# A change to a kernel

A Trainium2 kernel in raw Bass. Each change is traced through the code before it is run; then its result is given, and at the end why.

## The inputs

From the reference program:

~~~python
kernel_name = 'mk_perceiver_d1_seqx_r4_199f71'
~~~

The reference program's inputs, by name, type and shape:

~~~text
x: float32 [32, 64, 512]
ctx_2048: float32 [32, 256, 512]
mask_BxS2_bk0: bool [32, 256]
L0_attn_wq_a_w: float32 [384, 512]
L0_attn_wq_a_b: float32 [384]
L0_attn_q_norm_w: float32 [384]
L0_attn_wq_b_w: float32 [3072, 384]
L0_attn_wq_b_b: float32 [3072]
L0_attn_wkv_a_w: float32 [192, 512]
L0_attn_wkv_a_b: float32 [192]
L0_attn_kv_norm_w: float32 [128]
L0_attn_wkv_b_w: float32 [4096, 128]
L0_attn_wo_w: float32 [512, 2048]
L0_attn_wo_b: float32 [512]
L0_ffn_gate_w: float32 [512, 8]
L0_ffn_up_w: float32 [512, 2048]
L0_ffn_down_w: float32 [2048, 512]
L0_ffn_expert_weight: float32 [512, 512]
L0_ffn_ln_gamma: float32 [512]
L0_ffn_ln_beta: float32 [512]
~~~

## The kernel

This version passes the check below. Parts that the changes do not touch are left out, as marked.

~~~python
from contextlib import ExitStack
import concourse.bass as bass
from concourse import mybir
F32 = mybir.dt.float32
F32R = mybir.dt.float32r
BF16 = mybir.dt.bfloat16
U8 = mybir.dt.uint8
U16 = mybir.dt.uint16
ALU = mybir.AluOpType
ACT = mybir.ActivationFunctionType
AX_X = mybir.AxisListType.X
P = 128
BATCH, SEQ, HID, CTX = 32, 64, 512, 256
TOK = BATCH * SEQ
PAIRS = TOK // P
KH = HID // P
HEADS, QLR, KVLR, NOPE, ROPE, VD = 16, 384, 128, 128, 64, 128
KQ = QLR // P
QKD = NOPE + ROPE
ZW = QLR + KVLR + ROPE
# ... lines 21 to 24 left out
BIG = 1e30
# ... lines 26 to 30 left out
def bcast_rows(ap, rows=P):
# ... lines 32 to 38 left out
def room(shape, dt=F32):
    n = BYTES[dt]
    for d in shape[1:]:
        n *= d
    return -(-n // 32) * 32
class Area:
    def __init__(self, nc, stage, at, end):
        self.nc, self.stage, self.at, self.end = nc, stage, at, end
    def __call__(self, name, shape, dt=F32):
        t = self.nc.alloc_sbuf_tensor_at(self.stage + "_" + name, shape, dt, offset=self.at)
        self.at += room(shape, dt)
        assert self.at <= self.end, (name, self.at, self.end)
        return t
    def pair(self, name, shape):
        return self(name + "_hi", shape, F32R), self(name + "_lo", shape, F32R)
# ... lines 54 to 56 left out
class Memory:
    def __init__(self, nc):
        def at(name, shape, offset, dt=F32):
            return nc.alloc_sbuf_tensor_at("m_" + name, shape, dt, offset=offset)
        low = -(-nc.sbuf_base // 64) * 64
        base, top = low + 7168, 229344
        self.low = Area(nc, "m", low, base)
        end = top - 2176
# ... lines 65 to 71 stand in the diff
        half = room([P, HEADS * P])
        wq, wvo = room([P, KQ, WQ_COLS]), room([P, HEADS, HID])
        self.raw = at("raw", [P, RAW_A + RAW_B], base)
        self.keys_raw = self.raw[:, 0:HEADS * P].rearrange("p (h c) -> p h c", h=HEADS)
# ... lines 76 to 85 stand in the diff
        self.x_tiles = tail - OVER_X * tile
        ctx = tail + (PAIRS - OVER_X) * tile
        self.loads = Area(nc, "m", tail, ctx)
# ... lines 89 to 93 left out
        self.after = (a, end)
# ... lines 95 to 101 left out
        quad, part, z_in = 4 * tile, KH // 2 * room([P, 4 * P]), room([P, 4, ZW + ROPE])
        self.x2 = [over("x2_0", [P, 4, HID], tail), over("x2_1", [P, 4, HID], a)]
# ... lines 104 to 116 left out
        assert start + slots + 2 * tile + quad <= end
        at_lo = base + 2 * half + up
        xnT_lo = over("xnT_lo", [P, 2, (ctx + up - at_lo) // 4], at_lo, F32R)
        self.xnT = (xnT_hi, xnT_lo[:, :, 0:part // 4].rearrange("p a (k n) -> p a k n", k=KH // 2))
        free = Area(nc, "f", low + 3 * tile, base)
        self.stats, self.mv = ([free(f"{name}{n}", [P, 4, width]) for n in range(2)] for name, width in (("stats", 6), ("mv", 2)))
        self.ve, self.rstd = ([free(f"{name}{n}", [P, 4]) for n in range(2)] for name in ("ve", "rstd"))
        self.top, self.scale = free("top", [P, 4, 8]), free("scale", [P, 4])
class Banks:
    def __init__(self, nc, ctx):
        (self.turn0, self.free, self.score, self.prob, self.turn1, self.read, self.z0, self.z1) = (
            ctx.enter_context(nc.psum_tensor("b_" + n, [P, 512], F32))
            for n in "turn0 free score prob turn1 read z0 z1".split())
        self.ring = [self.turn0, self.free, self.score, self.prob]
def stage_x(nc, ctx, A, scratch, mem, banks, w):
    sb, pair = mem.rest, mem.rest.pair
    x_all = nc.alloc_sbuf_tensor_at("x_x_all", [P, PAIRS, HID], F32, offset=mem.x_tiles)
    RING = 4
# ... lines 135 to 144 left out
    probs = sb("probs", [P, CTX])
    pT = sb("pT", [P, CTX // P, P])
# ... lines 147 to 154 left out
    cos, sin = small[:, 0:ROPE], small[:, ROPE:2 * ROPE]
# ... lines 156 to 160 left out
    shift = [sb("shift0", [P, 1]), sb("shift1", [P, 1])]
# ... lines 162 to 178 left out
    x1_t = scratch["x1"].rearrange("(t p) d -> t p d", p=P)
    z_t = scratch["z"].rearrange("(t p) d -> t p d", p=P)
# ... lines 181 to 183 left out
    ZH = ZW // 2
# ... lines 185 to 256 left out
        return dict(store_z=store_z, store_x1=store_x1)
# ... lines 258 to 264 left out
        g.affine_select(out=ident[:], in_=ident[:], compare_op=ALU.not_equal, fill=1.0, base=0,
                        pattern=[[-1, P]], channel_multiplier=1).then_inc(s["consts"], 1)
# ... lines 267 to 281 left out
        def rotate(p, par):
            k, h = zb[:, par, QLR + KVLR:ZW], ROPE // 2
            pool.wait_ge(s["small_loaded"], 16)
            pool.wait_ge(s["z_rope"], p)
            pool.wait_ge(s["z_biased"], 2 * (p + 1))
            g.tensor_tensor(rope_tmp[:, 0, :], k, cos, ALU.mult).then_inc(s["z_parts"], 1)
            g.tensor_tensor(rope_tmp[:, 1, 0:h], k[:, h:ROPE], sin[:, 0:h], ALU.mult).then_inc(s["z_parts"], 1)
            g.tensor_tensor(rope_tmp[:, 1, h:ROPE], k[:, 0:h], sin[:, h:ROPE], ALU.mult).then_inc(s["z_parts"], 1)
            pool.wait_ge(s[f"z_stored{par}"], 8 * (p - par))
            pool.wait_ge(s["z_parts"], 3 * (p + 1))
            g.tensor_tensor(zbuf[:, par, QLR + KVLR:ZW], rope_tmp[:, 0, :], rope_tmp[:, 1, :], ALU.add).then_inc(s["z_rope"], 1)
# ... lines 293 to 306 left out
        return dict(latent_rstd=latent_rstd, rstd_of=rstd_of, rotate=rotate)
# ... lines 308 to 363 left out
        return dict(turned_probs=turned_probs, turned1_hi=turned1_hi, squares=squares, scale_q=scale_q,
                    norm1=lambda p: norm(1, p, xn1, x_all[:, p]))
# ... lines 366 to 369 left out
        def split(lo, src, hi, done):
            v.tensor_tensor(lo, src, hi.bitcast(F32), ALU.subtract).then_inc(done, 1)
# ... lines 372 to 404 left out
            v.tensor_reduce(negmax[:], b_score[:, 0:CTX], AX_X, ALU.max, negate=True).then_inc(s["maxed"], 1)
# ... lines 406 to 454 left out
        return dict(turned1_lo=turned1_lo, latent_var=latent_var, residual=residual,
                    latent_kv=latent_kv, bias=bias)
    def tensor(pe):
        t = nc.tensor
        def turn(dst, src, n=KH):
            for k in range(n):
                last = t.transpose(dst[:, P * k:P * k + P], src[:, P * k:P * k + P], ident[:])
            return last
# ... lines 463 to 498 left out
        def read(p):
# ... lines 500 to 503 left out
            for c in range(chunks):
                for b in range(2):
                    rows = slice(SEQ * b, SEQ * b + SEQ)
                    mm = t.matmul(b_read[rows], pT[:, c, rows], ctx_in[:, p % RING, chunks * b + c],
# ... lines 508 to 529 left out
        return dict(read=read, project=project, turn1=turn1)
# ... lines 531 to 536 left out
    return dict(sync=sync, gpsimd=gpsimd, scalar=scalar, vector=vector, tensor=tensor,
                tiles_stored=tiles_stored, over=over, s=s)
def stage_m(nc, ctx, A, scratch, mem, banks, w, x):
    NP_COLS = HEADS * NOPE
    T4 = 4
    TT = T4 * P
    GROUPS = PAIRS // T4
# ... lines 544 to 550 stand in the diff
    q_bias, rope_bias, ident, causal = mem.q_bias, mem.rope_bias, mem.ident, mem.causal
    load, low, sb = mem.loads, mem.low, Area(nc, "m", *mem.after)
# ... lines 553 to 583 stand in the diff
            slot(0, n, n)
        with eng.Fori(1, GROUPS - 1) as g:
            for n in range(UNITS):
# ... lines 587 to 589 left out
    def runs(g, n, lag=0):
        if not isinstance(g, int):
            return True
        u = UNITS * g + n - lag
# ... lines 594 to 599 stand in the diff
            sp.dma_start(sin[:], A["rope_sin_turned"]).then_inc(s["tables"], 16)
            sp.dma_start(wo_b[:], bcast_rows(A["L0_attn_wo_b"])).then_inc(s["tables"], 16)
        def first_z():
            for par in range(2):
                sp.wait_ge(x["s"][f"z_stored{par}"], 32)
# ... lines 605 to 611 stand in the diff
                sp.wait_ge(s["qpe_done"], 2 * u + m)
                for quad in range(4):
# ... lines 614 to 620 stand in the diff
                sp.wait_ge(s["kv_lo"], g + 1)
# ... lines 622 to 624 left out
                else:
# ... lines 626 to 632 stand in the diff
            slots(sp, lambda g, n, u: slot(g, n, u, z_read))
        return dict(load_tables=load_tables, first_z=first_z, groups=groups, swap=swap, store_x2=store_x2)
    def gpsimd(pool):
# ... lines 636 to 669 stand in the diff
            act.wait_ge(s["zq_turned"], T4 * g + j + 1)
            act.wait_ge(s["q_made"], 4 * UNITS * g)
            act.wait_ge(s["rope_made"], 2 * UNITS * g)
            a.copy(zT_hi[:, :, P * j:P * j + P],
                   b_r[j % 2][:, 0:KQ * P].rearrange("p (k n) -> p k n", k=KQ)).then_inc(s["zq_hi"], 1)
        def keys(g, half, bank):
            act.wait_ge(s[f"k_turned{half}"], g + 1)
            act.wait_ge(s["scored"], UNITS * g)
# ... lines 678 to 684 stand in the diff
            act.wait_ge(s["q_made"], 4 * u + h + 1)
            act.wait_ge(s["scored"], u)
# ... lines 687 to 708 stand in the diff
                exp(u - 1)
            for h in range(HU):
                q_part(n, u, h)
# ... lines 712 to 722 stand in the diff
            if n == 3 and has_next(g):
# ... lines 724 to 732 left out
        return dict(latent=latent, keys=keys, exp=exp,
                    groups=lambda values_hi: slots(act, lambda g, n, u: slot(g, n, u, values_hi)), q_part=q_part,
                    probs=probs, out=out)
    def vector(dve):
        v = nc.vector
        def split(lo, src, hi, done):
            v.tensor_tensor(lo, src, hi.bitcast(F32), ALU.subtract).then_inc(done, 1)
# ... lines 740 to 743 left out
        def values(g):
            dve.wait_ge(s["kv_hi"], g + 1)
# ... lines 746 to 797 stand in the diff
                if runs(g, n, 2):
# ... lines 799 to 809 stand in the diff
            if n == 3 and has_next(g):
                latent(g + 1, 0)
# ... lines 812 to 819 stand in the diff
            add(2)
# ... lines 821 to 823 left out
            add(3)
            if head and u >= UNITS * GROUPS - 3:
# ... lines 826 to 832 stand in the diff
                values(g)
            rotate((n + 1) % UNITS, u + 1, 0)
        def groups(values_lo, first_var):
            rotate(0, 0, 0)
# ... lines 837 to 845 stand in the diff
            for k in range(n):
# ... lines 847 to 853 stand in the diff
                pe.wait_ge(s["zq_lo"], T4 * g + j - 1)
            turn(b_r[j % 2], lambda k: z_in[:, j, P * k:P * k + P], KQ).then_inc(s["zq_turned"], 1)
        def turn_keys(g, half, bank):
            if not (isinstance(g, int) and g == 0):
                pe.wait_ge(s["x2_done"], T4 * (UNITS * g - 2))
            for k in range(2):
                last = turn(bank[:, 2 * P * k:2 * P * (k + 1)],
                            lambda j: z_in[:, 2 * half + j, P * (KQ + k):P * (KQ + k + 1)], 2)
            last.then_inc(s[f"k_turned{half}"], 1)
        def rope_half(g, n, u, m):
            if n == 0:
                pe.wait_ge(s["zq_lo"], T4 * (g + 1))
            if not (isinstance(u, int) and u < 2):
                pe.wait_ge(s["oT_lo"], 4 * (u - 2) + m + 1)
            elif u == 1:
                pe.wait_ge(s["by_cos"], m + 1)
            first = NP_COLS + PE_COLS * n + P * m
            cols = slice(first, first + P)
# ... lines 872 to 881 stand in the diff
                    if isinstance(u, int) and u == 0:
                        pe.wait_ge(s["k_done"], h + 1)
                    if not (isinstance(u, int) and u < 2):
                        pe.wait_ge(s["oT_lo"], 4 * (u - 2) + 2 + h + 1)
                    elif u == 1:
                        pe.wait_ge(s["q_done"], 2 + h + 1)
                else:
                    pe.wait_ge(s["q_done"], 4 * u + h - 1)
                cols = slice(NOPE * (HU * n + h), NOPE * (HU * n + h) + NOPE)
                for k in range(KQ):
# ... lines 892 to 943 stand in the diff
                return (g, n - lag) if n >= lag else (g - 1, n - lag + UNITS)
            def project_tile(i):
                if runs(g, n, 2):
                    project(before(2)[1], u - 2, i)
            head = isinstance(u, int)
# ... lines 949 to 959 left out
# ... lines 960 to 967 stand in the diff
# ... lines 968 to 972 left out
# ... lines 973 to 995 stand in the diff
# ... lines 996 to 1001 left out
        self.nc, self.A, self.mem, self.banks = nc, A, mem, banks
# ... lines 1003 to 1006 left out
    def bank(self, f):
# ... lines 1008 to 1047 left out
        self.nc.vector.tensor_copy(self.mem.rope_bias[:], self.banks.free[:, VECTORS:VECTORS + HP]).then_inc(self.s["cols"], 1)
        self.nc.vector.tensor_copy(self.vec_cols[:], self.banks.free[:, 0:VECTORS]).then_inc(self.s["cols"], 1)
    def tensor(self, pe):
        t, s, mem = self.nc.tensor, self.s, self.mem
# ... lines 1052 to 1071 left out
        return dict(fill_keys=fill_keys, fill_values=fill_values)
    def scalar(self, act):
        a, s, mem = self.nc.scalar, self.s, self.mem
# ... lines 1075 to 1082 left out
        return dict(keys_hi=keys_hi, values_hi=values_hi)
    def vector(self, dve):
        v, s, mem = self.nc.vector, self.s, self.mem
# ... lines 1086 to 1097 left out
        return dict(keys_lo=keys_lo, bias=bias, values_lo=values_lo)
    def gpsimd(self, pool):
        g, s, mem = self.nc.gpsimd, self.s, self.mem
# ... lines 1101 to 1113 left out
        return dict(rope_scaled=rope_scaled, rope_hi=rope_hi, rope_lo=rope_lo)
def stage_f(nc, ctx, A, scratch, out, mem, banks, m):
    T4 = 4
    TT = T4 * P
    GROUPS = PAIRS // T4
    LAST = GROUPS - 1
    HALF = HID // 2
# ... lines 1121 to 1123 left out
    def sem_set(names):
        return {n: ctx.enter_context(nc.semaphore("f_" + n)) for n in names.split()}
# ... lines 1126 to 1128 left out
    x2, xn, h, y, gamma, beta = mem.x2, mem.xn, mem.h, mem.y, mem.gamma, mem.beta
# ... lines 1130 to 1132 left out
    stats, mv, ve, rstd, top, scale = mem.stats, mem.mv, mem.ve, mem.rstd, mem.top, mem.scale
# ... lines 1134 to 1147 left out
    x2_t = scratch["x2"].rearrange("(g j p) d -> g p j d", j=T4, p=P)
# ... lines 1149 to 1171 left out
    def sync(sp):
        def load_x2(g):
            sp.dma_start(x2[g % 2][:], x2_t[g]).then_inc(s[f"x2_loaded{g % 2}"], 16)
        def load_weights(c):
            if ORDER[c] == "ex":
                sp.wait_ge(m["s"]["pv"], m["ALL"])
            if ORDER[c].startswith("down"):
                sp.wait_ge(m["s"]["projected"], 4 * (m["ALL"] - DOWN_CHUNKS + int(ORDER[c][4:]) + 1))
            if c >= FLIGHT:
                sp.wait_ge(w_loaded[c % FLIGHT], loaded_after[c - FLIGHT])
            for dst, src in chunks[c][3]:
                sp.dma_start(dst, src).then_inc(w_loaded[c % FLIGHT], 16)
        def load_small():
# ... lines 1185 to 1191 stand in the diff
                sp.wait_ge(s["out_done"], T4 * (g + 1))
                sp.dma_start(out_t[g], x2[g % 2][:]).then_inc(s[f"out_stored{g % 2}"], 16)
                if g + 2 < GROUPS:
# ... lines 1195 to 1201 left out
        return dict(load_x2=load_x2, load_weights=load_weights, load_small=load_small, second_x2=second_x2, groups=groups)
# ... lines 1203 to 1241 left out
        return dict(rsqrt=rsqrt, groups=groups)
# ... lines 1243 to 1268 left out
        def weigh(g, j):
            act.wait_ge(s["sum2"], T4 * g + j + 1)
            if g:
                act.wait_ge(s["out_done"], T4 * g)
            a.activation(y[j][:, 0:HALF], b_e[:, NEXP:NEXP + HALF], ACT.Copy, scale=scale[:, j:j + 1]).then_inc(s["weighted"], 1)
            a.activation(y[j][:, HALF:], b_g[:, 0:HALF], ACT.Copy, scale=scale[:, j:j + 1]).then_inc(s["weighted"], 1)
# ... lines 1275 to 1288 left out
        return dict(round_weights=round_weights, turned=turned, relu=relu, h_round=h_round, chunk=chunk, tail=tail, groups=groups)
# ... lines 1290 to 1372 left out
        return dict(first_var=first_var, norm0=norm0, split_weights=split_weights, turned=turned, square=square,
                    chunk=chunk, tail=tail, groups=groups)
    def tensor(pe):
        t = nc.tensor
        def turn(g, j):
            pe.wait_ge(s["norm0"], T4 * g + j + 1)
            if g and j < 2:
                pe.wait_ge(s["weighted"], 2 * T4 * g)
            elif j:
                pe.wait_ge(s["xT_lo"], T4 * g + j - 1 if g else 1)
            for k in range(KH):
                last = t.transpose(bank_t(g, j)[:, P * k:P * k + P], xn[:, P * k:P * k + P], ident[:])
            last.then_inc(s["turned"], 1)
# ... lines 1386 to 1449 left out
        return dict(turn=turn, up=up, chunk=chunk, tail=tail, groups=groups)
    return dict(s=s, sync=sync, gpsimd=gpsimd, scalar=scalar, vector=vector, tensor=tensor, CHUNKS=CHUNKS)
def program(nc, A, scratch, out):
    with ExitStack() as ctx:
        mem, banks = Memory(nc), Banks(nc, ctx)
        weights = Weights(nc, ctx, A, mem, banks)
        X = stage_x(nc, ctx, A, scratch, mem, banks, weights)
        M = stage_m(nc, ctx, A, scratch, mem, banks, weights, X)
        F = stage_f(nc, ctx, A, scratch, out, mem, banks, M)
        L = PAIRS - 1
        G, U = PAIRS // 4 - 1, HEADS * PAIRS // 16 - 1
# ... lines 1461 to 1488 left out
        def _(pool):
# ... lines 1490 to 1504 left out
            x["rotate"](L, L % 2)
# ... lines 1506 to 1514 stand in the diff
        def _(act):
            x, w, m = X["scalar"](act), weights.scalar(act), M["scalar"](act)
# ... lines 1517 to 1584 left out
        def _(dve):
# ... lines 1586 to 1624 left out
            m["groups"](w["values_lo"], lambda j: f["first_var"](0, j))
            m["shift"](U - 1)
            dve.wait_ge(M["s"]["x1_biased"], PAIRS)
# ... lines 1628 to 1633 stand in the diff
            f["turned"](0, 1)
            f["norm0"](0, 2)
            m["residual"](G, U - 2, 1)
# ... lines 1637 to 1639 left out
            m["residual"](G, U - 2, 2)
            f["turned"](0, 3)
# ... lines 1642 to 1648 stand in the diff
            m["shift"](U)
            m["residual"](G, U - 1, 1)
# ... lines 1651 to 1659 stand in the diff
            m["out"](U, 0)
# ... lines 1661 to 1672 left out
        def _(pe):
# ... lines 1674 to 1704 left out
            pe.wait_ge(weights.s["lo"], weights.FILLS - weights.LATE)
# ... lines 1706 to 1737 stand in the diff
            for c in range(3, 16):
# ... lines 1739 to 1743 left out
def rope_tables():
# ... lines 1745 to 1747 left out
    cos, sin = np.cos(f).astype(np.float32), np.sin(f).astype(np.float32)
    return np.concatenate([cos, cos], 1), np.concatenate([-sin, sin], 1)
# ... lines 1750 to 1756 stand in the diff
    rows = np.zeros((BATCH, TOK), np.uint16)
    rows[np.arange(TOK) // SEQ, np.arange(TOK)] = one
    return rows
def laid_out(inputs):
# ... lines 1761 to 1766 left out
    rows = np.concatenate([inputs["L0_attn_wq_a_b"], inputs["L0_attn_wkv_a_b"], inputs["L0_attn_kv_norm_w"]])
    return {
        "small": np.concatenate([np.concatenate([np.concatenate(rope_tables(), 1)] * 2, 0), np.tile(rows, (P, 1))], 1),
# ... lines 1770 to 1780 left out
def kernel(**inputs):
# ... lines 1782 to 1786 left out
    arrays.update((name, np.ascontiguousarray(a)) for name, a in laid_out(inputs).items())
    arrays["picks"] = picks()
    arrays["rope_cos_turned"], arrays["rope_sin_turned"] = rope_tables_turned()
    A = {n: nc.dram_tensor(n + "_dram", a.shape, mybir.dt.from_np(a.dtype), kind="ExternalInput").ap()
         for n, a in arrays.items()}
    out = nc.dram_tensor("out_dram", (BATCH, SEQ, HID), F32, kind="ExternalOutput").ap()
    scratch = {n: nc.dram_tensor(n + "_scratch", shape, F32, kind="Internal").ap()
               for n, shape in (("x1", (TOK, HID)), ("z", (TOK, ZW)), ("x2", (TOK, HID)))}
# ... lines 1795 to 1797 left out
~~~

## The check

Each version is built for the chip and then run in the instruction-level simulator with its race detector on. The run must end, and the outputs must be finite and agree with the reference within bounds. A version can fail by a data race, a semaphore race, a deadlock, NaN or inf, wrong values, a read of memory that it has not written, or a refusal by the build. The simulator fills memory that was never written with NaN and refuses most reads of bytes that still belong to an earlier tile. The race detector takes semaphore waits and drains, with what follows from them, as order. Queue order serves between TensorE's matmuls and transposes, except in the row-tile case below; on another engine it does not order a compute instruction's write after an earlier compute instruction's read, whatever the distance. It also counts as data races, when nothing orders them, two engines on one PSUM bank and 32-partition quadrant, reads included; two matmuls from different row tiles of one tiling mode into one bank and quadrant; and two Pool instructions in which different Q7 cores both read or both write the same 16 partitions, the cores being counted from each operand's start partition. A wait on an engine's compute instruction covers its earlier compute instructions. Most reads of SBUF or PSUM bytes last written under another tensor's name are refused, padding included.

## Change 1, to the kernel above

~~~diff
--- before.py
+++ after.py
@@ -65,7 +65,7 @@
         kept = Area(nc, "m", end, top)
         self.vec_rows, self.vec_cols = kept("vec_rows", [VECTORS + HP, P]), kept("vec_cols", [P, VECTORS])
         self.ident = kept("ident", [P, P])
-        self.causal = kept("causal", [P, SEQ])
+        self.causal = kept("causal", [P, HEADS // 4 * 32])
         self.q_bias, self.rope_bias = kept("q_bias", [P, HEADS]), kept("rope_bias", [P, HP])
         self.neg_half, self.eps = kept("neg_half", [P, 4]), kept("eps", [P, 4])
         tile = room([P, HID])
@@ -76,10 +76,10 @@
         self.values_raw = self.raw[:, HEADS * P:2 * HEADS * P].rearrange("p (h c) -> p h c", h=HEADS)
         self.wq_raw = self.raw[:, 2 * HEADS * P:2 * HEADS * P + KQ * WQ_COLS].rearrange("p (k n) -> p k n", k=KQ)
         self.out_raw = self.raw[:, 2 * HEADS * P + KQ * WQ_COLS:].rearrange("p (h n) -> p h n", h=HEADS)
-        unit = [P, HEADS // 4 * 2 * P]
+        unit = [P, 6 * HEADS // 4 * 32]
         self.sc, self.pT_hi = at("sc", unit, base), at("pT_hi", unit, base, F32R)
-        self.pT_lo = at("pT_lo", unit, base + room(unit), F32R)
-        self.oT_hi = at("oT_hi", [P, HEADS // 4, 4 * P], base + 2 * room(unit), F32R)
+        self.pT, self.pT_lo = at("pT", unit, base + room(unit)), at("pT_lo", unit, base + room(unit), F32R)
+        self.oT_hi = at("oT_hi", [P, HEADS // 4, 4 * P], base + half, F32R)
         self.wq_lo = at("wq_lo", [P, KQ, WQ_COLS], base + 2 * half, F32R)
         self.wvo_lo = at("wvo_lo", [P, HEADS, HID], base + 2 * half + wq, F32R)
         tail = base + 2 * half + wq + wvo
@@ -544,7 +544,9 @@
     HU = 4
     UNITS = HEADS // HU
     PE_COLS = HU * ROPE
-    TILES = (2, 3, 0, 1)
+    QB = SEQ // 2
+    BLOCKS = 6 * HU
+    PARTS = P // QB
     def sem_set(names):
         return {n: ctx.enter_context(nc.semaphore("m_" + n)) for n in names.split()}
     wq_hi, wq_lo, wvo_hi, wvo_lo = mem.wq_hi, mem.wq_lo, mem.wvo_hi, mem.wvo_lo
@@ -553,31 +555,35 @@
     z_in = load("z_in", [P, T4, ZW + ROPE])
     wo_b = load("wo_b", [P, HID])
     by_sin, swapped = low("by_sin", [P, TT]), low("swapped", [P, TT])
-    cos, sin = low("cos", [P, SEQ]), low("sin", [P, SEQ])
-    HB = T4 * HU
-    mx, es, rs = low("mx", [P, HB]), low("es", [P, HB]), low("rs", [P, HB])
+    cos, sin = low("cos", [P, 2 * P]), low("sin", [P, 2 * P])
+    tops, mx, adds, es, rs = (low(n, [P, 2, 3, HU]) for n in "tops mx adds es rs".split())
     x1 = sb("x1", [P, T4, HID])
     oT_lo = sb("oT_lo", [P, HU, TT], F32R)
     kv_hi, kv_lo = sb.pair("kv", [P, T4, KVLR])
-    keys_all = sb("keys", [P, 2, T4, 2, SEQ])
+    keys_all = sb("keys", [P, 2, T4, PARTS, QB])
     qT = sb("qT", [P, HU, TT])
     qpe = sb("qpe", [P, HU // 2, TT])
     zT_hi, zT_lo = sb.pair("zT", [P, KQ, TT])
-    sc, pT_hi, pT_lo, oT_hi = mem.sc, mem.pT_hi, mem.pT_lo, mem.oT_hi
-    HALF = HB * SEQ // 2
-    z_t = scratch["z"].rearrange("(g j p) d -> g p j d", j=T4, p=P)
+    sc, pT, pT_hi, pT_lo, oT_hi = mem.sc, mem.pT, mem.pT_hi, mem.pT_lo, mem.oT_hi
+    def by_part(name):
+        return scratch[name].rearrange("(g c t k) d -> g c k t d", c=PARTS, t=T4, k=QB)
+    def part(c):
+        return slice(QB * c, QB * c + QB)
+    z_t = by_part("z")
     z_loaded = ctx.enter_context(nc.semaphore("m_z_loaded"))
+    Z_LOADS = 32 * PARTS
     def load_z(sp, g):
-        sp.dma_start(z_in[:, :, 0:ZW], z_t[g]).then_inc(z_loaded, 16)
-        sp.dma_start(z_in[:, :, ZW:ZW + ROPE], z_t[g][:, :, QLR + KVLR:ZW]).then_inc(z_loaded, 16)
+        for c in range(PARTS):
+            sp.dma_start(z_in[part(c), :, 0:ZW], z_t[g, c]).then_inc(z_loaded, 16)
+            sp.dma_start(z_in[part(c), :, ZW:ZW + ROPE], z_t[g, c][:, :, QLR + KVLR:ZW]).then_inc(z_loaded, 16)
     b_q, b_s, b_w, b_r = ([banks.z0, banks.z1], [banks.turn0, banks.free], [banks.score, banks.prob], [banks.turn1, banks.read])
-    b_o = [b_q, b_r]
+    b_o = b_q + b_r
     s = sem_set("x1_loaded x1_biased tables x2_stored setup consts "
                 "zq_turned zq_hi zq_lo k_turned0 k_turned1 k_done kv_hi kv_lo rope_made by_sin swapped by_cos "
-                "qpe_done q_made q_done scored masked s_turned maxed shifted exped added inverted normed p_turned pT_hi pT_lo "
+                "qpe_done q_made q_done scored s_turned masked maxed topped shifted exped added totalled inverted normed p_turned "
+                "pT_hi pT_lo "
                 "pv oT_hi oT_lo projected x2_done")
-    x1_t = scratch["x1"].rearrange("(g j p) d -> g p j d", j=T4, p=P)
-    x2_t = scratch["x2"].rearrange("(g j p) d -> g p j d", j=T4, p=P)
+    x1_t, x2_t = by_part("x1"), by_part("x2")
     SCALE = float(QKD) ** -0.5
     def slots(eng, slot):
         for n in range(UNITS):
@@ -594,6 +600,8 @@
         return 0 <= u < UNITS * GROUPS
     def has_next(g):
         return not isinstance(g, int) or g + 1 < GROUPS
+    def of_part(oT, c):
+        return oT[:].rearrange("p h (t c q) -> p c t h q", t=T4, c=PARTS)[:, c]
     def sync(sp):
         def load_tables():
             sp.dma_start(cos[:], A["rope_cos_turned"]).then_inc(s["tables"], 16)
@@ -605,7 +613,8 @@
             load_z(sp, 0)
         def store_x2(g):
             sp.wait_ge(s["x2_done"], T4 * UNITS * (g + 1))
-            sp.dma_start(x2_t[g], x1[:]).then_inc(s["x2_stored"], 16)
+            for c in range(PARTS):
+                sp.dma_start(x2_t[g, c], x1[part(c)]).then_inc(s["x2_stored"], 16)
         def swap(u):
             for m in range(HU // 2):
                 sp.wait_ge(s["by_sin"], 2 * u + m + 1)
@@ -614,7 +623,8 @@
                     to, of = slice(32 * quad, 32 * quad + 32), slice(32 * (quad ^ 1), 32 * (quad ^ 1) + 32)
                     sp.dma_start(swapped[to], by_sin[of]).then_inc(s["swapped"], 16)
         def load_x1(g):
-            sp.dma_start(x1[:], x1_t[g]).then_inc(s["x1_loaded"], 16)
+            for c in range(PARTS):
+                sp.dma_start(x1[part(c)], x1_t[g, c]).then_inc(s["x1_loaded"], 16)
         def slot(g, n, u, z_read):
             swap(u)
             if n == 0:
@@ -626,7 +636,7 @@
                     z_read()
             if n == 1 and runs(g, n, UNITS):
                 store_x2(g - 1)
-                sp.wait_ge(s["x2_stored"], 16 * g)
+                sp.wait_ge(s["x2_stored"], 16 * PARTS * g)
                 load_x1(g)
         def groups(z_read):
             load_x1(0)
@@ -636,34 +646,42 @@
         q = nc.gpsimd
         q.memset(causal[:], 0.0).then_inc(s["setup"], 1)
         pool.wait_ge(s["setup"], 1)
-        for half in range(2):
-            rows = slice(SEQ * half, SEQ * half + SEQ)
-            q.affine_select(out=causal[rows], in_=causal[rows], compare_op=ALU.is_ge, fill=-BIG, base=0,
-                            pattern=[[1, SEQ]], channel_multiplier=-1).then_inc(s["consts"], 1)
-        pool.wait_ge(s["consts"], 2)
-        def rope_add(u):
-            for m in range(HU // 2):
-                pool.wait_ge(s["by_cos"], 2 * u + m + 1)
-                pool.wait_ge(s["swapped"], 64 * (2 * u + m + 1))
-                q.tensor_tensor(qpe[:, m], qpe[:, m], swapped[:], ALU.add).then_inc(s["qpe_done"], 1)
+        for c in range(PARTS):
+            rows = causal[part(c)].rearrange("p (h k) -> p h k", k=QB)
+            q.affine_select(out=rows, in_=rows, compare_op=ALU.is_ge, fill=-BIG, base=0,
+                            pattern=[[0, HU], [-1, QB]], channel_multiplier=1).then_inc(s["consts"], 1)
+        pool.wait_ge(s["consts"], PARTS)
+        def rope_add(u, m):
+            pool.wait_ge(s["by_cos"], 2 * u + m + 1)
+            pool.wait_ge(s["swapped"], 64 * (2 * u + m + 1))
+            q.tensor_tensor(qpe[:, m], qpe[:, m], swapped[:], ALU.add).then_inc(s["qpe_done"], 1)
         def bias_x1(g):
-            pool.wait_ge(s["x1_loaded"], 16 * (g + 1))
-            for j in TILES:
+            pool.wait_ge(s["x1_loaded"], 16 * PARTS * (g + 1))
+            for j in range(T4):
                 q.tensor_tensor(x1[:, j], x1[:, j], wo_b[:], ALU.add).then_inc(s["x1_biased"], 1)
+        def mask(u):
+            pool.wait_ge(s["s_turned"], 2 * (u + 1))
+            own = sc[:].rearrange("p (b w n) -> p b w n", b=2, w=3)[:, :, 0::2]
+            q.tensor_tensor(own, own, causal[:].unsqueeze(1).unsqueeze(1).broadcast_to([P, 2, 2, HU * QB]),
+                            ALU.add).then_inc(s["masked"], 1)
         def norm(u):
             pool.wait_ge(s["inverted"], u + 1)
-            e = sc[:].rearrange("p (n k) -> p n k", k=SEQ)
-            q.tensor_tensor(e, e, rs[:].unsqueeze(2).broadcast_to([P, HB, SEQ]), ALU.mult).then_inc(s["normed"], 1)
+            e = sc[:].rearrange("p (n k) -> p n k", k=QB)
+            q.tensor_tensor(e, e, rs[:].rearrange("p b w h -> p (b w h)").unsqueeze(2).broadcast_to([P, BLOCKS, QB]),
+                            ALU.mult).then_inc(s["normed"], 1)
         def slot(g, n, u):
             if runs(g, n, 1):
+                mask(u - 1)
+            rope_add(u, 0)
+            if runs(g, n, 1):
                 norm(u - 1)
-            rope_add(u)
+            rope_add(u, 1)
             if n == 1:
                 bias_x1(g)
         def groups():
             pool.wait_ge(s["tables"], 48)
             slots(pool, slot)
-        return dict(groups=groups, rope_add=rope_add, norm=norm)
+        return dict(groups=groups, rope_add=rope_add, mask=mask, norm=norm)
     def scalar(act):
         a = nc.scalar
         def latent(g, j):
@@ -678,7 +696,7 @@
             a.copy(keys_all[:, :, 2 * half:2 * half + 2].rearrange("p x j b k -> p x (j b k)"),
                    bank[:].rearrange("p (x n) -> p x n", x=2)).then_inc(s["k_done"], 1)
         def values(g):
-            act.wait_ge(z_loaded, 32 * (g + 1))
+            act.wait_ge(z_loaded, Z_LOADS * (g + 1))
             act.wait_ge(s["pv"], UNITS * g)
             a.copy(kv_hi[:], z_in[:, :, QLR:QLR + KVLR]).then_inc(s["kv_hi"], 1)
         def q_part(n, u, h):
@@ -687,22 +705,17 @@
             a.activation(qT[:, h], b_q[h % 2][:], ACT.Identity,
                          bias=q_bias[:, HU * n + h:HU * n + h + 1]).then_inc(s["q_done"], 1)
         def probs(u):
-            for half in range(2):
-                act.wait_ge(s["p_turned"], 2 * u + half + 1)
-                act.wait_ge(s["pv"], u)
-                a.copy(pT_hi[:, HALF * half:HALF * half + HALF], b_s[half][:]).then_inc(s["pT_hi"], 1)
+            act.wait_ge(s["p_turned"], u + 1)
+            act.wait_ge(s["pv"], u)
+            a.copy(pT_hi[:], pT[:]).then_inc(s["pT_hi"], 1)
         def out(u):
             act.wait_ge(s["pv"], u + 1)
             act.wait_ge(s["projected"], T4 * u)
-            for half in (1, 0):
-                for b in range(2):
-                    a.copy(oT_hi[:, :, 2 * P * half:2 * P * half + 2 * P].rearrange("p h (j b q) -> p b j h q", j=2, b=2)[:, b],
-                           b_o[half][b][:].rearrange("p (j h q) -> p j h q", j=2, h=HU)).then_inc(s["oT_hi"], 1)
+            for c in (2, 3, 0, 1):
+                a.copy(of_part(oT_hi, c), b_o[c][:].rearrange("p (t h q) -> p t h q", t=T4, h=HU)).then_inc(s["oT_hi"], 1)
         def exp(u):
-            for half in range(2):
-                act.wait_ge(s["shifted"], 2 * u + half + 1)
-                a.activation(sc[:, HALF * half:HALF * half + HALF], sc[:, HALF * half:HALF * half + HALF],
-                             ACT.Exp, scale=SCALE).then_inc(s["exped"], 1)
+            act.wait_ge(s["shifted"], u + 1)
+            a.activation(sc[:], sc[:], ACT.Exp, scale=SCALE).then_inc(s["exped"], 1)
         def slot(g, n, u, values_hi):
             head = isinstance(u, int)
             if runs(g, n, 1):
@@ -712,11 +725,11 @@
             if head and u == 0:
                 for j in range(2):
                     values_hi(HEADS - w.LATE + j)
+            if runs(g, n, 1):
+                probs(u - 1)
             if n == 3 and has_next(g):
                 for j in range(2):
                     latent(g + 1, j)
-            if runs(g, n, 1):
-                probs(u - 1)
             if head and u == 1:
                 for j in range(2, w.LATE):
                     values_hi(HEADS - w.LATE + j)
@@ -746,52 +759,60 @@
             split(kv_lo[:], z_in[:, :, QLR:QLR + KVLR], kv_hi[:], s["kv_lo"])
         def rotate(n, u, m):
             def times(table, dst, done):
-                v.scalar_tensor_tensor(dst.rearrange("p (b q) -> p b q", q=SEQ),
-                                       b_r[m][:].rearrange("p (b q) -> p b q", q=SEQ),
+                v.scalar_tensor_tensor(dst.rearrange("p (b q) -> p b q", b=2),
+                                       b_r[m][:].rearrange("p (b q) -> p b q", b=2),
                                        rope_bias[:, HU // 2 * n + m:HU // 2 * n + m + 1],
-                                       table[:].unsqueeze(1).broadcast_to([P, 2 * T4, SEQ]), ALU.add, ALU.mult).then_inc(s[done], 1)
+                                       table[:].unsqueeze(1).broadcast_to([P, 2, 2 * P]), ALU.add, ALU.mult).then_inc(s[done], 1)
             dve.wait_ge(s["rope_made"], 2 * u + m + 1)
             dve.wait_ge(s["swapped"], 64 * (2 * u + m))
             times(sin, by_sin[:], "by_sin")
             dve.wait_ge(s["scored"], u)
             times(cos, qpe[:, m], "by_cos")
         def probs(u):
-            for half in range(2):
-                dve.wait_ge(s["pT_hi"], 2 * u + half + 1)
-                split(pT_lo[:, HALF * half:HALF * half + HALF], b_s[half][:], pT_hi[:, HALF * half:HALF * half + HALF], s["pT_lo"])
+            dve.wait_ge(s["pT_hi"], u + 1)
+            split(pT_lo[:], pT[:], pT_hi[:], s["pT_lo"])
         def out(u, half):
             for b in range(2):
+                c = 2 * half + b
                 dve.wait_ge(s["oT_hi"], 4 * u + 2 * (1 - half) + b + 1)
-                split(oT_lo[:, :, 2 * P * half:2 * P * half + 2 * P].rearrange("p h (j b q) -> p b j h q", j=2, b=2)[:, b],
-                      b_o[half][b][:].rearrange("p (j h q) -> p j h q", j=2, h=HU),
-                      oT_hi[:, :, 2 * P * half:2 * P * half + 2 * P].rearrange("p h (j b q) -> p b j h q", j=2, b=2)[:, b], s["oT_lo"])
-        def mask(u):
+                split(of_part(oT_lo, c), b_o[c][:].rearrange("p (t h q) -> p t h q", t=T4, h=HU), of_part(oT_hi, c), s["oT_lo"])
+        def turn_scores(u):
             dve.wait_ge(s["scored"], u + 1)
+            to = sc[:].rearrange("p (w n) -> p w n", w=6)
             for h in range(2):
-                v.tensor_tensor(sc[:].rearrange("p (n h q) -> p n h q", h=2, q=SEQ)[:, :, h],
-                                b_s[h][:].rearrange("p (n q) -> p n q", q=SEQ),
-                                causal[:].unsqueeze(1).broadcast_to([P, HB // 2, SEQ]), ALU.add).then_inc(s["masked"], 1)
+                v.transpose(to[:, :, P // 2 * h:P // 2 * h + P // 2],
+                            b_s[h][:, 0:3 * P].rearrange("p (w n) -> p w n", w=6)).then_inc(s["s_turned"], 1)
+        def turn_probs(u):
+            dve.wait_ge(s["normed"], u + 1)
+            dve.wait_ge(s["pv"], u)
+            v.transpose(pT[:], sc[:]).then_inc(s["p_turned"], 1)
+        def over_keys(u, own, both, op, done, behind):
+            e = sc[:].rearrange("p (b w h k) -> p b w h k", b=2, w=3, h=HU)
+            for b in range(2):
+                v.tensor_reduce(both[:, b, 1:3], e[:, b, 1:3], AX_X, op).then_inc(s[done], 1)
+            v.tensor_reduce(own[:, :, 0], e[:, :, 0], AX_X, op).then_inc(s[done], 1)
+            dve.wait_ge(s[done], 3 * (u + 1))
+            v.tensor_tensor(own[:, :, 1:3], both[:, :, 1].unsqueeze(2).broadcast_to([P, 2, 2, HU]),
+                            both[:, :, 2].unsqueeze(2).broadcast_to([P, 2, 2, HU]), op).then_inc(s[behind], 1)
         def shift(u):
-            for half in range(2):
-                dve.wait_ge(s["s_turned"], 2 * u + half + 1)
-                rows = b_s[half][:].rearrange("p (n k) -> p n k", k=SEQ)
-                top = mx[:, HB // 2 * half:HB // 2 * half + HB // 2]
-                v.tensor_reduce(top, rows, AX_X, ALU.max).then_inc(s["maxed"], 1)
-                dve.wait_ge(s["maxed"], 2 * u + half + 1)
-                v.tensor_tensor(sc[:, HALF * half:HALF * half + HALF].rearrange("p (n k) -> p n k", k=SEQ), rows,
-                                top.unsqueeze(2).broadcast_to([P, HB // 2, SEQ]), ALU.subtract).then_inc(s["shifted"], 1)
+            dve.wait_ge(s["masked"], u + 1)
+            over_keys(u, mx, tops, ALU.max, "maxed", "topped")
+            dve.wait_ge(s["topped"], u + 1)
+            rows = sc[:].rearrange("p (n k) -> p n k", k=QB)
+            v.tensor_tensor(rows, rows, mx[:].rearrange("p b w h -> p (b w h)").unsqueeze(2).broadcast_to([P, BLOCKS, QB]),
+                            ALU.subtract).then_inc(s["shifted"], 1)
         def invert(u):
-            dve.wait_ge(s["exped"], 2 * (u + 1))
+            dve.wait_ge(s["exped"], u + 1)
             dve.wait_ge(s["normed"], u)
-            v.tensor_reduce(es[:], sc[:].rearrange("p (n k) -> p n k", k=SEQ), AX_X, ALU.add).then_inc(s["added"], 1)
-            dve.wait_ge(s["added"], u + 1)
+            over_keys(u, es, adds, ALU.add, "added", "totalled")
+            dve.wait_ge(s["totalled"], u + 1)
             v.reciprocal(rs[:], es[:]).then_inc(s["inverted"], 1)
         def residual(g, u, i):
             dve.wait_ge(s["projected"], T4 * u + i + 1)
             dve.wait_ge(s["x1_biased"], T4 * g + i + 1)
             if not (isinstance(u, int) and u == 0):
                 dve.wait_ge(s["x2_done"], T4 * u + i - (T4 - 1))
-            v.tensor_tensor(x1[:, TILES[i]], b_w[i % 2][:], x1[:, TILES[i]], ALU.add).then_inc(s["x2_done"], 1)
+            v.tensor_tensor(x1[:, i], b_w[i % 2][:], x1[:, i], ALU.add).then_inc(s["x2_done"], 1)
         def slot(g, n, u, values_lo, first_var):
             head = isinstance(u, int)
             def add(i):
@@ -799,11 +820,15 @@
                     residual(g if n >= 2 else g - 1, u - 2, i)
             if runs(g, n, 1):
                 shift(u - 1)
+            rotate(n, u, 1)
+            if runs(g, n, 1):
                 invert(u - 1)
-            rotate(n, u, 1)
             if head and u == 0:
                 for j in range(2):
                     values_lo(HEADS - w.LATE + j)
+            if runs(g, n, 1):
+                turn_probs(u - 1)
+                probs(u - 1)
             add(0)
             if head and u >= UNITS * GROUPS - 3:
                 first_var(2 * (u - UNITS * GROUPS + 3))
@@ -812,8 +837,6 @@
             add(1)
             if n == 3 and has_next(g):
                 latent(g + 1, 1)
-            if runs(g, n, 1):
-                probs(u - 1)
             if head and u == 1:
                 for j in range(2, w.LATE):
                     values_lo(HEADS - w.LATE + j)
@@ -826,7 +849,7 @@
                 first_var(2 * (u - UNITS * GROUPS + 3) + 1)
             if runs(g, n, 1):
                 out(u - 1, 1)
-            mask(u)
+            turn_scores(u)
             if runs(g, n, 1):
                 out(u - 1, 0)
             if n == 0:
@@ -837,9 +860,9 @@
             slots(dve, lambda g, n, u: slot(g, n, u, values_lo, first_var))
         def tables():
             dve.wait_ge(s["tables"], 48)
-            dve.wait_ge(s["consts"], 2)
+            dve.wait_ge(s["consts"], PARTS)
         return dict(latent=latent, groups=groups, rotate=rotate, invert=invert, probs=probs, out=out,
-                    mask=mask, shift=shift, residual=residual, tables=tables)
+                    turn_scores=turn_scores, turn_probs=turn_probs, shift=shift, residual=residual, tables=tables)
     def tensor(pe):
         t_ = nc.tensor
         def turn(dst, src, n):
@@ -847,7 +870,7 @@
                 last = t_.transpose(dst[:, P * k:P * k + P], src(k), ident[:])
             return last
         def turn_latent(g, j):
-            pe.wait_ge(z_loaded, 32 * (g + 1))
+            pe.wait_ge(z_loaded, Z_LOADS * (g + 1))
             if j < 2:
                 pe.wait_ge(s["by_cos"], 2 * UNITS * g)
             else:
@@ -872,10 +895,6 @@
             for k in range(KQ):
                 mm = mm3(nc, b_r[m][:], (wq_hi[:, k, cols], wq_lo[:, k, cols]), (zT_hi[:, k], zT_lo[:, k]), k == 0, k == KQ - 1)
             mm.then_inc(s["rope_made"], 1)
-        def turn_scores(u):
-            pe.wait_ge(s["masked"], 2 * (u + 1))
-            for half in range(2):
-                turn(b_s[half], lambda k: sc[:, HALF * half + P * k:HALF * half + P * k + P], HB // 4).then_inc(s["s_turned"], 1)
         def q_unit(g, n, u):
             for h in range(HU):
                 if h < 2:
@@ -892,52 +911,53 @@
                     mm = mm3(nc, b_q[h % 2][:], (wq_hi[:, k, cols], wq_lo[:, k, cols]), (zT_hi[:, k], zT_lo[:, k]),
                              k == 0, k == KQ - 1)
                 mm.then_inc(s["q_made"], 1)
-        def turn_probs(u):
-            pe.wait_ge(s["normed"], u + 1)
-            for half in range(2):
-                turn(b_s[half], lambda k: sc[:, HALF * half + P * k:HALF * half + P * k + P], HB // 4).then_inc(s["p_turned"], 1)
         def project(n, u, i):
-            pe.wait_ge(s["oT_lo"], 4 * u + (2 if i < 2 else 4))
+            pe.wait_ge(s["oT_lo"], 4 * u + 4)
             pe.wait_ge(s["x2_done"], T4 * u + i - 1 if not isinstance(u, int) or T4 * u + i else 0)
-            tok = slice(P * TILES[i], P * TILES[i] + P)
+            tok = slice(P * i, P * i + P)
             for h in range(HU):
-                head = HU * n + h
+                head = HU * n + 2 * (h % 2) + h // 2
                 mm = mm3(nc, b_w[i % 2][:], (oT_hi[:, h, tok], oT_lo[:, h, tok]), (wvo_hi[:, head], wvo_lo[:, head]),
                          h == 0, h == HU - 1)
             mm.then_inc(s["projected"], 1)
-        def weigh(g, u, half, last=False):
+        def weigh(g, u, last=False):
             pe.wait_ge(s["kv_lo"], g + 1)
             if not last:
                 pe.wait_ge(s["q_done"], 4 * (u + 2))
                 pe.wait_ge(s["by_cos"], 2 * (u + 2))
-            pe.wait_ge(s["pT_lo"], 2 * u + half + 1)
-            for j in (2 * half, 2 * half + 1):
-                cols = slice(HU * SEQ * (j % 2), HU * SEQ * (j % 2 + 1))
-                of = slice(HU * SEQ * j, HU * SEQ * (j + 1))
+            pe.wait_ge(s["pT_lo"], u + 1)
+            for b in range(2):
                 for n, (kv, p) in enumerate(((kv_hi, pT_lo), (kv_lo, pT_hi), (kv_hi, pT_hi))):
-                    for b in range(2):
-                        rows = slice(SEQ * b, SEQ * b + SEQ)
-                        mm = t_.matmul(b_o[j // 2][b][:, cols], kv[rows, j], p[rows, of], start=n == 0, stop=n == 2)
-            if half:
-                mm.then_inc(s["pv"], 1)
+                    for k in range(2):
+                        cols = slice(2 * P * b + P * k, 2 * P * b + 2 * P)
+                        of = slice(3 * P * b + 2 * P * k, 3 * P * b + 2 * P + P * k)
+                        for c in range(PARTS):
+                            mm = t_.matmul(b_o[c][:, cols], kv[part(c), 2 * b + k], p[part(c), of],
+                                           start=n == 0 and k == 0, stop=n == 2 and k == 1)
+            mm.then_inc(s["pv"], 1)
         def scores(g, u):
             pe.wait_ge(s["q_done"], 4 * (u + 1))
             pe.wait_ge(s["qpe_done"], 2 * (u + 1))
             pe.wait_ge(s["k_done"], 2 * (g + 1))
-            pe.wait_ge(s["pT_lo"], 2 * u)
-            out = [bank[:].rearrange("p (j m q) -> p j m q", j=T4, m=HU // 2) for bank in b_s]
-            for j in range(T4):
-                for h in range(2):
-                    for b in range(2):
-                        rows, tok = slice(SEQ * b, SEQ * b + SEQ), slice(SEQ * (2 * j + b), SEQ * (2 * j + b) + SEQ)
-                        t_.matmul(out[h][rows, j], keys_all[:, 0, j, b], qT[:, h::2, tok], start=j == 0, stop=False)
-            for j in range(T4):
-                for h in range(2):
-                    for b in range(2):
-                        rows, of = slice(SEQ * b, SEQ * b + SEQ), slice(SEQ * h, SEQ * h + SEQ)
-                        tok = slice(SEQ * (2 * j + b), SEQ * (2 * j + b) + SEQ)
-                        mm = t_.matmul(out[h][rows, j], keys_all[of, 1, j, b], qpe[of, :, tok], start=False,
-                                       stop=j == T4 - 1)
+            pe.wait_ge(s["s_turned"], 2 * u)
+            W = HU // 2 * QB
+            def cols(b, k):
+                return slice(3 * W * b + 2 * W * k, 3 * W * b + 2 * W + W * k)
+            def queries(q, b, k, c):
+                return q.rearrange("p m (t c q) -> p c t m q", t=T4, c=PARTS)[:, c, 2 * b + k:2 * b + 2]
+            for b in range(2):
+                for k in range(2):
+                    for h in range(2):
+                        for c in range(PARTS):
+                            t_.matmul(b_s[h][part(c), cols(b, k)], keys_all[:, 0, 2 * b + k, c], queries(qT[:, h::2], b, k, c),
+                                      start=b == 0 and k == 0, stop=False)
+            for b in range(2):
+                for k in range(2):
+                    for h in range(2):
+                        for c in range(PARTS):
+                            of = slice(SEQ * h, SEQ * h + SEQ)
+                            mm = t_.matmul(b_s[h][part(c), cols(b, k)], keys_all[of, 1, 2 * b + k, c], queries(qpe[of], b, k, c),
+                                           start=False, stop=b == 1 and k == 1)
             mm.then_inc(s["scored"], 1)
         def slot(g, n, u, fill_values):
             def before(lag):
@@ -960,8 +980,6 @@
             project_tile(1)
             if n == 3 and has_next(g):
                 turn_latent(g + 1, 1)
-            if runs(g, n, 1):
-                turn_probs(u - 1)
             if head and u == 1:
                 for j in range(2, w.LATE):
                     fill_values(HEADS - w.LATE + j)
@@ -973,23 +991,20 @@
             if runs(g, n, 1):
                 if n == 3 and has_next(g):
                     pe.wait_ge(s["zq_lo"], T4 * (g + 2))
-                for half in range(2):
-                    weigh(before(1)[0], u - 1, half)
+                weigh(before(1)[0], u - 1)
             scores(g, u)
             if n == 3 and has_next(g):
                 for half in range(2):
                     turn_keys(g + 1, half, b_w[half])
             ahead = (g, n + 1) if n < 3 else (g + 1, 0)
             rope_half(*ahead, u + 1, 0)
-            turn_scores(u)
             rope_half(*ahead, u + 1, 1)
         def groups(fill_values):
             slots(pe, lambda g, n, u: slot(g, n, u, fill_values))
         return dict(turn_latent=turn_latent, turn_keys=turn_keys, rope_half=rope_half, groups=groups, q_unit=q_unit,
-                    project=project, turn_probs=turn_probs, weigh=weigh, scores=scores,
-                    turn_scores=turn_scores)
+                    project=project, weigh=weigh, scores=scores)
     return dict(sync=sync, gpsimd=gpsimd, scalar=scalar, vector=vector, tensor=tensor, s=s, b_q=b_q,
-                ALL=UNITS * GROUPS)
+                ALL=UNITS * GROUPS, X2_STORES=16 * PARTS)
 class Weights:
     R = 4
     KEY_FILLS = HEADS // R * KQ
@@ -1185,7 +1200,7 @@
             sp.dma_start(gamma[:], bcast_rows(A["L0_ffn_ln_gamma"])).then_inc(s["small"], 16)
             sp.dma_start(beta[:], bcast_rows(A["L0_ffn_ln_beta"])).then_inc(s["small"], 16)
         def second_x2():
-            sp.wait_ge(m["s"]["x2_stored"], 16 * GROUPS)
+            sp.wait_ge(m["s"]["x2_stored"], m["X2_STORES"] * GROUPS)
             load_x2(1)
         def groups():
             for g in range(LAST):
@@ -1506,9 +1521,12 @@
             w["rope_lo"](1)
             m["groups"]()
             f = F["gpsimd"](pool)
+            m["mask"](U - 1)
             f["rsqrt"](0, 0)
+            m["rope_add"](U, 0)
             m["norm"](U - 1)
-            m["rope_add"](U)
+            m["rope_add"](U, 1)
+            m["mask"](U)
             m["norm"](U)
             f["groups"]()
         @block.scalar
@@ -1628,6 +1646,7 @@
             f["norm0"](0, 0)
             m["invert"](U - 1)
             m["rotate"](3, U, 1)
+            m["turn_probs"](U - 1)
             f["turned"](0, 0)
             f["norm0"](0, 1)
             m["residual"](G, U - 2, 0)
@@ -1642,7 +1661,7 @@
             m["residual"](G, U - 2, 3)
             f["split_weights"](0)
             m["out"](U - 1, 1)
-            m["mask"](U)
+            m["turn_scores"](U)
             m["out"](U - 1, 0)
             f["split_weights"](1)
             m["residual"](G, U - 1, 0)
@@ -1651,9 +1670,10 @@
             m["invert"](U)
             m["residual"](G, U - 1, 2)
             f["split_weights"](2)
-            m["residual"](G, U - 1, 3)
+            m["turn_probs"](U)
             f["split_weights"](3)
             f["square"](0, 0)
+            m["residual"](G, U - 1, 3)
             m["probs"](U)
             f["square"](0, 1)
             m["out"](U, 1)
@@ -1706,32 +1726,26 @@
             m["groups"](w["fill_values"])
             f = F["tensor"](pe)
             m["q_unit"](G, 3, U)
-            pe.wait_ge(M["s"]["shifted"], 2 * U)
+            pe.wait_ge(M["s"]["s_turned"], 2 * U)
             f["turn"](0, 0)
             m["project"](1, U - 2, 0)
             f["turn"](0, 1)
             m["project"](1, U - 2, 1)
-            pe.wait_ge(F["s"]["xT_lo"], 2)
-            m["turn_probs"](U - 1)
             pe.wait_ge(M["s"]["by_cos"], 2 * (U + 1))
             f["turn"](0, 2)
             m["project"](1, U - 2, 2)
             f["turn"](0, 3)
             m["project"](1, U - 2, 3)
             pe.wait_ge(F["s"]["xT_lo"], 4)
-            for half in range(2):
-                m["weigh"](G, U - 1, half)
+            m["weigh"](G, U - 1)
             m["scores"](G, U)
-            m["project"](2, U - 1, 0)
-            m["turn_scores"](U)
-            for i in range(1, 4):
+            for i in range(3):
                 m["project"](2, U - 1, i)
             f["up"](0, 0)
-            m["turn_probs"](U)
             f["up"](0, 1)
-            m["weigh"](G, U, 0, last=True)
+            m["project"](2, U - 1, 3)
             pe.wait_ge(F["s"]["relu"], 2)
-            m["weigh"](G, U, 1, last=True)
+            m["weigh"](G, U, last=True)
             f["up"](0, 2)
             for i in range(4):
                 m["project"](3, U, i)
@@ -1750,7 +1764,7 @@
 def rope_tables_turned():
     import numpy as np
     cos, sin = rope_tables()
-    return np.ascontiguousarray(np.concatenate([cos, cos], 1).T), np.ascontiguousarray(np.concatenate([-sin, -sin], 1).T)
+    return (np.tile(np.concatenate([t, t], 1).T.reshape(P, 2, 1, SEQ // 2), (1, 1, 4, 1)).reshape(P, 2 * P) for t in (cos, -sin))
 def picks():
     import numpy as np
     one = 0x3F80
~~~

### Trace

1. The hunks, in order.
- Memory: `causal` becomes [P,128]. `sc`, `pT_hi`, `pT`, `pT_lo` become [P,768]. `oT_hi` moves to `base + half`.
- stage_m constants and the `low` area: `cos`, `sin` go from [P,64] to [P,256]. `mx, es, rs` become `tops mx adds es rs`, each [P,2,3,HU].
- DRAM views by 32-token part; four times as many loads and stores, with new counts.
- Pool: new causal select, `mask`, split `rope_add`.
- ScalarE: one `probs` copy, one `exp`, four `out` copies.
- VectorE: table shape, DVE transposes replacing PE transposes, reductions by block.
- TensorE: `scores`, `weigh`, `project` re-tiled; `turn_scores`, `turn_probs` removed.
- stage_f and program: store count, tail order. Host: turned tables.

2. Token order. `"(g c t k) d -> g c k t d"` puts token 128c+32t+k of a group on partition 32c+k, tile t. One part holds two sequences, t=0,1 and t=2,3. After the PE transpose the column is 128t+32c+k, which matches `"(t c q)"`. The host table repeats positions 32(t%2)+q over four c, giving [P,256], and `b=2` repeats it over 512 columns. The sign is kept: `-sin` equals the former concatenation of `-sin`. This closes.

3. Load counts. `Z_LOADS = 32 * PARTS` = 128, and `load_z` issues 8 DMAs of 16 = 128. x1 makes 64 per group and is waited as `16 * PARTS * (g + 1)`. x2 stores make 64, and stage_f waits 64·4. All agree.

4. Scores. With W=64, `cols(0,0)` is 0:128, `cols(0,1)` 128:192, `cols(1,0)` 192:320 and `cols(1,1)` 320:384. Moving sizes are (2-k)·2·32 = 128 or 64, so shapes agree. `start` is set on the first matmul of each bank and quadrant only; later columns have clear bits and overwrite, as the Trainium skill's PSUM page allows for disjoint columns. In the rope pass row tile h writes only `b_s[h]`, so two row tiles never share a bank. `pe.wait_ge(s["s_turned"], 2 * u)` frees the banks from the DVE reads.

5. DVE transposes. Source [P,6,64] in PSUM, target `sc` with 128-column blocks and 64 columns per h. The 32×32 blocks give queries on partitions, and the slot order is 2h+m for head 2m+h. `head = HU * n + 2 * (h % 2) + h // 2` undoes it. The second transpose is [P,768] to [P,768], 24 whole blocks.

6. Mask. Blocks w=0 and w=2 are diagonal; `[:, :, 0::2]` picks them. The select keeps p-k ≥ 0, query at or after key. `kept` grows by 256 bytes: 512 (vec_rows) + 4·VECTORS + 512 + 512 + 64 + rope_bias + 64. The transposed rows need VECTORS+HP ≤ 128, so with HP=8 (16 heads of 64 over 128) VECTORS ≤ 120, and the total is at most 2176, the space reserved.

7. `sc` and `pT_hi` share bytes, as do `pT` and `pT_lo`. Does `pT_hi` land on live `sc`? `act.wait_ge(s["p_turned"], u + 1)` follows the DVE read of `sc`. `turn_scores(u)` rewrites `sc` after `scored`, which follows `weigh(u-1)` on PE, the last reader of `pT_hi`. The split reads `pT` and writes the same element as `pT_lo`, and the next `turn_probs` waits on `pv`. `oT_hi` at 8192 begins above 2·3072. Closed.

8. Weigh. Part c reads rows 32c into bank `b_o[c]`: four row tiles, four banks. For b=0, k=0 covers p columns 0:256 into bank columns 0:256, and k=1 covers 256:384 into 128:256. For n=0, k=1 the bits are set, so it adds. The b=1 `start` comes after b=0 is complete and erases bits only. `out` takes c=2,3,0,1, which agrees with the rope and q waits on `oT_lo`.

9. The `low` area in bytes. `by_sin` 2048, `swapped` 2048, `cos` 1024, `sin` 1024: 6144. The five small buffers are 2·3·4·4 = 96 each: 6624 in all, within 7168 if the area starts empty. Before, the sum was 4096+512+192 = 4800.
 Who else uses the bytes from 6144 on? `free = Area(nc, "f", low + 3 * tile, base)` is unchanged, and 3·2048 = 6144. From there stage_f places `stats0` 6144, `stats1` 6240, `mv0` 6336, `mv1` 6368, `ve0` 6400, `ve1` 6432, `rstd0` 6464, `rstd1` 6496, `top` 6528, `scale` 6656 to 6688.
 Stage_m now has `tops` 6144, `mx` 6240, `adds` 6336, `es` 6432, `rs` 6528 to 6624. The two sets formerly lay apart; now they coincide: `mv0` is the start of `adds`, and `rstd0` lies in `es`.
 If other lines took x bytes of `low` first, x is at most 544, and stage_m then covers x to x+6624. Some of 6144:6688 is still shared, with `sin` or these buffers.

10. Are the lifetimes disjoint? GROUPS is 4 and UNITS 4, so U=15. `if head and u >= UNITS * GROUPS - 3:` calls `first_var(0, j)` inside `groups`: j=0,1 in slot 13 and j=2,3 in slot 14. Slot 14 then runs `shift(13)` and `invert(13)` before its own `first_var`. `over_keys(u, es, adds, ...)` writes `adds[:, 0, 1:3]`, bytes 16 to 48 of `adds`, and `adds[:, 1, 1:3]`, bytes 64 to 96.

11. Step 10 needs exact bytes. `mv0[:, j]` holds bytes 8j to 8j+8 of that spot. So `adds[:, 0, 1:3]` hits j=2,3, written in slot 14 after `invert(13)`; j=0,1 at bytes 0 to 16 are not hit. Bytes 64 to 96 are `ve0`. `mv0` for j=2,3 therefore stands until `invert(U-1)`, and that instruction is placed after `f["norm0"](0, 0)` but before `f["norm0"](0, 1)`, `(0, 2)` and the last tile.

12. So in the tail `m["invert"](U - 1)` writes `adds` over `mv0[:, 2:4]`. It also writes all of `es` (`own[:, :, 0]` and `own[:, :, 1:3]`), whose bytes 32 to 64 are `rstd0`. `f["norm0"](0, 1)` and `f["norm0"](0, 2)` follow on the same queue and have to normalise tiles 1 and 2 of group 0 with its statistics. The bodies of `first_var`, `rsqrt` and `norm0` are left out, but the names bound from `mem.mv` and `mem.rstd` have this purpose. A read of `rstd0[:, 1]` there finds bytes last written as `es`. The check refuses such a read.

13. Could a race be met earlier? `shift(u)` waits on `masked`, which follows `turn_scores` after the earlier `first_var`, so DVE reuse of `stats0` against `tops` is ordered. Pool's `rsqrt(0, 0)` precedes `norm0(0, 0)`, and `invert(U-1)` follows that on DVE if the norm waits for it. A Pool write into `es` bytes unordered with a DVE access remains possible through left-out lines, but none is shown.

14. Remaining tail: PE weighs U after `relu`, and `project(2, U-1, 3)` precedes it, while its `residual` comes after `turn_probs(U)`. That needs only `normed`, so no cycle shows.

15. Ranking. The attention mapping, counts and PSUM groups hold. The enlarged `low` buffers reach stage_f's statistics, live from slot 13 on, and `invert(U-1)` overwrites `rstd0` and part of `mv0` before later `norm0` reads. This happens on every schedule. The forecast is a refused read of bytes last written under another tensor's name; wrong values or a race are the next likeliest forms.

Verdict before the run: it reads memory that it has not written, or goes out of bounds (chance of passing: 13 in 100).

### Result

The version read memory that it had not written, or went out of bounds.

~~~text
RuntimeError: Attempt to read data for sbuf tensor f_rstd0_106 (id: 63) accessed memory that's potentially conflicting with
  - m_es_158 (line 48, 
~~~

## Trying a fix

Steps 9 to 12 found this fault. The message's `f_rstd0_106` is `rstd0`, at bytes 6464 to 6496 of `low`; its `m_es_158` is `es`, at 6432 to 6528, rewritten whole by `invert(U-1)`. The text is cut after line 48, the allocation in `Area`. Stage_f's statistics need bytes of their own.

~~~diff
--- before.py
+++ after.py
@@ -119,5 +119,5 @@
         xnT_lo = over("xnT_lo", [P, 2, (ctx + up - at_lo) // 4], at_lo, F32R)
         self.xnT = (xnT_hi, xnT_lo[:, :, 0:part // 4].rearrange("p a (k n) -> p a k n", k=KH // 2))
-        free = Area(nc, "f", low + 3 * tile, base)
+        free = Area(nc, "f", low + 3 * tile + 5 * room([P, 2, 3, HEADS // 4]), base)
         self.stats, self.mv = ([free(f"{name}{n}", [P, 4, width]) for n in range(2)] for name, width in (("stats", 6), ("mv", 2)))
         self.ve, self.rstd = ([free(f"{name}{n}", [P, 4]) for n in range(2)] for name in ("ve", "rstd"))
~~~

The statistics now start at 6144 + 5·96 = 6624, where the five small buffers end, and their 544 bytes end at 7168, exactly `base`. No byte is spare, but the assertion admits equality. That `low` starts empty is likely: otherwise `sin` would overlap `stats0`, with a refusal already in slot 13. The failure stopped the run in the tail, so the reordered end of the kernel could still hide a race or a cycle. A pass is somewhat likelier than not. Chance of passing: 66 in 100.

The patched version passed the check.

The pass confirms the shared bytes as the fault, and the patch cures it without a wait or a loss from change 1; it was not run on a chip. It does not show which instruction made the refused read. That `low` starts empty stays a guess at left-out lines, marked likely in the forecast, and the byte numbers rest on it. No other printed place shows the same slip.

## Why change 1 failed

The deciding rule is the check's: most reads of bytes last written under another tensor's name are refused, this one among them. No assertion guarded it, because each `Area` tests only its own end. Before the change stage_m's buffers, if the area starts empty, ended below stage_f's fixed start, so the distance alone protected the statistics. A chip would be harmed too (not run): the code gives both tensors the same bytes, so the refused read would return softmax sums. That later tiles are scaled by that value is inferred from the names, since the body of `norm0` is left out.

The trace in hindsight. Steps 9 and 12 decided it. Step 12 rested on left-out bodies of `rsqrt` and `norm0`; the message confirms a refused read of `rstd0`, though not which instruction made it. Step 1 is wrong that `oT_hi` moves: the former `base + 2 * room(unit)` was `base` + 2·4096, and `half` is 8192, so the address is the same. Step 14 is wrong that `turn_probs(U)` needs only `normed`: it also waits for `pv` to reach U, which `weigh(G, U - 1)` gives earlier on TensorE; the pass bears out that no cycle follows. Step 13's possible Pool race was never shown; the patch parts those bytes, so its pass does not decide whether change 1 had one. Step 6 inferred HP and left VECTORS bounded, not printed.

To carry over. When buffers are added or enlarged in an area packed by a running offset, recompute its end and compare it with every other area started at a fixed offset in the same range, then check whether both sets are live together across the stage overlap.
